# A change to a kernel

A Trainium2 kernel in Tile for eight cores. Each change is traced through the code before it is run; then its result is given, and at the end why.

## The inputs

From the reference program:

~~~python
kernel_name = 'mk_adj_preln_d4_adj_r2_2ba728'
~~~

The reference program's inputs, by name, type and shape, before any split over the cores:

~~~text
x: bfloat16 [4096, 128]
adj: bfloat16 [4096, 4096]
L0_gnn_W_in: bfloat16 [128, 128]
L0_gnn_W_out: bfloat16 [128, 128]
L1_gnn_W: bfloat16 [128, 128]
L1_gnn_b: bfloat16 [128]
L2_gnn_W: bfloat16 [128, 128]
L2_gnn_b: bfloat16 [128]
L3_gnn_W: bfloat16 [128, 128]
L3_gnn_b: bfloat16 [128]
~~~

## The kernel

This version passes the check below.

~~~python
from concourse import mybir
from concourse.masks import make_identity
BF = mybir.dt.bfloat16
F32 = mybir.dt.float32
ACT = mybir.ActivationFunctionType
ALU = mybir.AluOpType
EPS = 1e-5
NC_ = 8
T = 4
def input_shard_spec():
    rows = ("core_a", "core_b", "hbm")
    return {"adj": (rows, None), "x": (rows, None)}
def kernel(tc, ins, outs):
    nc = tc.nc
    out = outs[0]
    groups = [list(range(NC_))]
    with (
        tc.sbuf_pool(name="sb", bufs=1) as sb,
        tc.sbuf_pool(name="wk", bufs=4) as wk,
        tc.psum_pool(name="ps", bufs=2) as ps,
        tc.psum_pool(name="pz", bufs=1) as pz,
        tc.manual_schedule(
            engines={
                mybir.EngineType.PE, mybir.EngineType.SP, mybir.EngineType.Pool,
                mybir.EngineType.DVE, mybir.EngineType.Activation,
            }
        ),
    ):
        tab = sb.tile([128, 1], F32, name="tab")
        nc.vector.memset(tab[:], 0.0)
        nc.scalar.activation(tab[:], tab[:], ACT.Silu)
        x_bf = sb.tile([128, T, 128], BF, name="x_bf")
        nc.sync.dma_start(
            out=x_bf[:].rearrange("p (h s) f -> p h s f", h=2),
            in_=ins["x"][:, :].rearrange("(h p s) f -> p h s f", h=2, s=2),
        )
        w0 = sb.tile([128, 256], BF, name="w0")
        nc.scalar.dma_start(out=w0[:, 0:128], in_=ins["L0_gnn_W_in"][:, :])
        nc.scalar.dma_start(out=w0[:, 128:256], in_=ins["L0_gnn_W_out"][:, :])
        a = []
        for h in range(2):
            for cg in range(2):
                tiles = []
                for t in range(T):
                    t_ = sb.tile([128, 4, 256], BF, name=f"a{h}{cg}_{t}")
                    nc.sync.dma_start(
                        out=t_[:],
                        in_=ins["adj"][:, :].rearrange(
                            "(i p s) (c h j) -> i s h p c j", i=2, s=2, c=NC_, h=2
                        )[t // 2, t % 2, h, :, 4 * cg : 4 * cg + 4, :],
                    )
                    tiles.append(t_)
                a.append(tiles)
        w = []
        for l in (1, 2, 3):
            t_ = sb.tile([128, 128], BF, name=f"w{l}")
            nc.sync.dma_start(out=t_[:], in_=ins[f"L{l}_gnn_W"][:, :])
            w.append(t_)
        brow = sb.tile([128, 128], BF, name="brow")
        nc.gpsimd.memset(brow[:], 0.0)
        nc.sync.dma_start(out=brow[0:1, :], in_=ins["L1_gnn_b"][:].unsqueeze(0))
        bb = sb.tile([128, 3, 128], BF, name="bb")
        for k, l in enumerate((1, 2, 3)):
            nc.sync.dma_start(out=bb[:, k, :], in_=ins[f"L{l}_gnn_b"][:].unsqueeze(0).broadcast_to([128, 128]))
        warm = sb.tile([128, 512], BF, name="warm")
        nc.vector.memset(warm[:], 0.0)
        wps = pz.tile([128, 512], F32, name="wps", tag="z3")
        for k in range(8):
            nc.tensor.matmul(wps[:], warm[:, 0:128], warm[:], start=True, stop=True)
        idf = sb.tile([128, 128], F32, name="idf")
        make_identity(nc, idf[:])
        idb = sb.tile([128, 128], BF, name="idb")
        nc.vector.tensor_copy(idb[:], idf[:])
        e0 = sb.tile([128, 128], BF, name="e0")
        nc.vector.memset(e0[:], 0.0)
        nc.vector.memset(e0[0:1, :], 1.0)
        epsc = sb.tile([128, 1], F32, name="epsc")
        nc.vector.memset(epsc[:], EPS)
        mhalf = sb.tile([128, T], F32, name="mhalf")
        nc.vector.memset(mhalf[:], -0.5)
        xh = [sb.tile([128, 2, 128], F32, name=f"x{h}") for h in range(2)]
        xt = [xh[t // 2][:, t % 2, :] for t in range(T)]
        degp1_all = sb.tile([128, T], F32, name="degp1")
        degp1 = [degp1_all[:, t : t + 1] for t in range(T)]
        at_g = [sb.tile([128, 4, 512, 2], BF, name=f"at{g}") for g in range(4)]
        def at(c, jq, iq):
            return at_g[2 * (jq // 2) + c // 4][:, c % 4, iq * 128 : (iq + 1) * 128, jq % 2]
        def rstd(var, n, name, dp1=None):
            ve = wk.tile([128, n], F32, name=name + "v")
            if dp1 is None:
                nc.vector.tensor_scalar(ve[:], var, EPS, None, ALU.add)
            else:
                nc.vector.scalar_tensor_tensor(ve[:], var, EPS, dp1, ALU.add, ALU.mult)
            rs = wk.tile([128, n], F32, name=name)
            nc.gpsimd.tensor_tensor(rs[:], ve[:], mhalf[:, 0:n], ALU.pow)
            return rs
        def layernorm(src, dst, dp1=None):
            st = wk.tile([128, 6], F32, name="st")
            nc.vector.bn_stats(st[:], src)
            mv = wk.tile([128, 2], F32, name="mv")
            nc.vector.bn_aggr(mv[:], st[:])
            rs = rstd(mv[:, 1:2], 1, "rs", dp1)
            tmp = wk.tile([128, 128], F32, name="lt")
            nc.vector.tensor_scalar(tmp[:], src, mv[:, 0:1], 0.0, ALU.subtract, ALU.max)
            nc.gpsimd.tensor_scalar(dst[:], tmp[:], rs[:], 1.0, ALU.mult, ALU.mult)
        def transposes(g, t):
            a32 = a[g][t][:].rearrange("p c j -> p (c j)").bitcast(F32).rearrange("p (c q) -> p c q", c=4)
            tr = ps.tile([128, 4, 128], F32, name="tr", tag="tr")
            for c in range(4):
                nc.tensor.transpose(tr[:, c, :], a32[:, c, :], idf[:])
            at32 = at_g[g][:].rearrange("p c i v -> p (c i v)").bitcast(F32).rearrange("p (c i) -> p c i", c=4)
            nc.vector.tensor_copy(at32[:, :, t * 128 : (t + 1) * 128], tr[:])
        gi = sb.tile([128, T, 130], BF, name="gi")
        go = [sb.tile([128, 2, 130], BF, name=f"go{k}") for k in range(2)]
        for t_ in [gi] + go:
            nc.vector.memset(t_[:, :, 128:130], 1.0)
        st0 = sb.tile([128, T, 6], F32, name="st0")
        mv0 = sb.tile([128, T, 2], F32, name="mv0")
        for k in range(T):
            nc.vector.bn_stats(st0[:, k, :], x_bf[:, k, :])
        for k in range(T):
            nc.vector.bn_aggr(mv0[:, k, :], st0[:, k, :])
        rs0 = rstd(mv0[:, :, 1], T, "rs0")
        h0 = sb.tile([128, T, 128], BF, name="h0")
        for k in range(T):
            nc.vector.tensor_scalar(h0[:, k, :], x_bf[:, k, :], mv0[:, k, 0:1], 0.0, ALU.subtract, ALU.max)
        h0t_ps = pz.tile([128, T, 128], BF, name="h0t_ps", tag="z0")
        for t in range(T):
            nc.tensor.transpose(h0t_ps[:, t, :], h0[:, t, :], idb[:])
        h0t = [sb.tile([128, 2, 128], BF, name=f"h0t{k}") for k in range(2)]
        nc.scalar.copy(h0t[0][:], h0t_ps[:, 0:2, :])
        nc.vector.tensor_copy(h0t[1][:], h0t_ps[:, 2:4, :])
        go_ps = pz.tile([128, T, 128], F32, name="go_ps", tag="z1")
        gi_ps = pz.tile([128, T, 128], F32, name="gi_ps", tag="z2")
        def times_w0(g_ps, lo):
            for t in range(T):
                nc.tensor.matmul(
                    g_ps[:, t, :], h0t[t // 2][:, t % 2, :], w0[:, lo : lo + 128], start=True, stop=True
                )
        times_w0(go_ps, 128)
        for t in range(2):
            nc.scalar.activation(go[0][:, t, 0:128], go_ps[:, t, :], ACT.Copy, scale=rs0[:, t : t + 1])
        nc.vector.tensor_tensor(
            go[1][:, :, 0:128], go_ps[:, 2:4, :], rs0[:, 2:4].unsqueeze(2).broadcast_to([128, 2, 128]), ALU.mult
        )
        transposes(0, 0)
        times_w0(gi_ps, 0)
        for t in range(T):
            nc.scalar.activation(gi[:, t, 0:128], gi_ps[:, t, :], ACT.Copy, scale=rs0[:, t : t + 1])
        for t in range(T):
            nc.gpsimd.tensor_copy(xt[t], x_bf[:, t, :])
        gall = sb.tile([128, NC_, T, 130], BF, name="gall")
        pmsg = [sb.tile([128, NC_, 2, 130], BF, name=f"pmsg{h}") for h in range(2)]
        pall = [sb.tile([128, NC_, 2, 130], BF, name=f"pall{h}") for h in range(2)]
        hall = [[sb.tile([128, NC_, 128], BF, name=f"h{l}_{t}") for t in range(T)] for l in range(4)]
        hown = [[sb.tile([128, 128], BF, name=f"o{l}_{t}") for t in range(T)] for l in range(4)]
        fin = [sb.tile([128, NC_, 2, 128], BF, name=f"fin{h}") for h in range(2)]
        fown = [[sb.tile([128, 128], BF, name=f"fo{t}") for t in range(T)]][0]
        for h in range(2):
            nc.gpsimd.memset(pmsg[h][:, :, :, 129:130], 0.0)
        shared = [gall[:], pall[0][:], pall[1][:], fin[0][:], fin[1][:]] + [t_[:] for l in hall for t_ in l]
        with tc.collective(replica_groups=groups, shared_outs=shared, sems=23) as cc:
            sems = list(cc.sems)
            def gather(dst, src):
                s = sems.pop()
                inc = cc.remote_dma_broadcast_einops(dst, src, remote_sem=s, repeat="R p f -> S p R f")
                cc.wait_inc(s, inc, acquire=[dst])
            def exchange(dst, src):
                s = sems.pop()
                d, r = (t_[:].rearrange("p c a b -> p c (a b)") for t_ in (dst, src))
                inc = cc.remote_dma_broadcast_einops(d, r, remote_sem=s, rearrange="R P S F -> S P R F")
                cc.wait_inc(s, inc, acquire=[dst[:]])
            gather(gall[:].rearrange("p c t f -> p c (t f)"), gi[:].rearrange("p t f -> p (t f)"))
            acc = [pz.tile([128, 129], F32, name=f"acc{t}", tag=f"z{t}") for t in range(T)]
            def partials(g, k):
                h, c = g // 2, 4 * (g % 2) + k
                a4 = [t_[:, k].rearrange("p (q s) -> p q s", s=2) for t_ in a[g]]
                pp = ps.tile([128, 2, 129], F32, name="pp", tag="pp")
                for s in range(2):
                    for t in range(T):
                        nc.tensor.matmul(
                            pp[:, s, :], a4[t][:, :, s], go[t // 2][:, t % 2, 0:129], start=(t == 0), stop=(t == T - 1)
                        )
                nc.scalar.copy(pmsg[h][:, c, :, 0:129], pp[:])
                if c == NC_ - 1:
                    exchange(pall[h], pmsg[h])
            def a_gi(t, halfway=None):
                n = 0
                for jh in range(2):
                    for c in range(NC_):
                        for v in range(2):
                            jq = 2 * jh + v
                            nc.tensor.matmul(
                                acc[t][:], at(c, jq, t), gall[:, c, jq, 0:129], start=(n == 0), stop=(n == 31)
                            )
                            n += 1
                    if jh == 0 and halfway is not None:
                        halfway()
            def inv_deg(col, n, name):
                dg = wk.tile([128, n], F32, name=name + "g")
                nc.vector.tensor_copy(dg[:], col)
                dm = wk.tile([128, n], F32, name=name + "m")
                nc.vector.scalar_tensor_tensor(dm[:], dg[:], 0.0, dg[:], ALU.is_le, ALU.max)
                r = wk.tile([128, n], F32, name=name + "r")
                nc.vector.reciprocal(r[:], dm[:])
                return r, dg
            def col_part_0():
                for t in range(2):
                    sm = wk.tile([128, 130], F32, name="sm")
                    nc.vector.tensor_reduce(
                        sm[:], pall[0][:, :, t, :].rearrange("p r f -> p f r"), mybir.AxisListType.X, ALU.add
                    )
                    rc, _ = inv_deg(sm[:, 128:129], 1, "ce")
                    nc.vector.scalar_tensor_tensor(xt[t], sm[:, 0:128], rc[:], xt[t], ALU.mult, ALU.add)
            def col_part(h):
                sps = ps.tile([128, 2, 130], F32, name="sps", tag="tr")
                for r in range(NC_):
                    nc.tensor.matmul(
                        sps[:].rearrange("p t f -> p (t f)"), idb[:], pall[h][:, r, :, :].rearrange("p t f -> p (t f)"),
                        start=(r == 0), stop=(r == NC_ - 1),
                    )
                rc, _ = inv_deg(sps[:, :, 128], 2, "cd")
                for k in range(2):
                    t = 2 * h + k
                    nc.vector.scalar_tensor_tensor(
                        xt[t], sps[:, k, 0:128], rc[:, k : k + 1], xt[t], ALU.mult, ALU.add
                    )
            def row_part(t):
                rr, dg = inv_deg(acc[t][:, 128:129], 1, "rd")
                nc.vector.scalar_tensor_tensor(xt[t], acc[t][:, 0:128], rr[:], xt[t], ALU.mult, ALU.add)
                layernorm(xt[t], hown[0][t])
                gather(hall[0][t][:], hown[0][t][:])
                nc.vector.tensor_scalar(degp1[t], dg[:], 1.0, None, ALU.add)
            order = [(g, k) for g in range(4) for k in range(4)]
            for n in range(16):
                if n < 15:
                    transposes(*order[n + 1])
                partials(*order[n])
                if n == 13:
                    col_part_0()
            a_gi(0)
            row_part(0)
            a_gi(1)
            row_part(1)
            a_gi(2, lambda: col_part(1))
            row_part(2)
            a_gi(3)
            row_part(3)
            pending = []
            def tick():
                for p in list(pending):
                    p[0] -= 1
                    if p[0] <= 0:
                        pending.remove(p)
                        p[1]()
            def flush():
                while pending:
                    pending.sort(key=lambda p: p[0])
                    pending.pop(0)[1]()
            def start_steps(steps):
                for after, emit in steps:
                    if after == 0:
                        emit()
                    else:
                        pending.append([after, emit])
            def layer(l, blocks, own, finish):
                z, left = {}, {iq: T for iq in range(T)}
                for jq, iqs in blocks:
                    for iq in iqs:
                        if iq not in z:
                            z[iq] = pz.tile([128, 128], F32, name=f"z{iq}", tag=f"z{iq}")
                        left[iq] -= 1
                    for c in range(NC_):
                        for iq in iqs:
                            nc.tensor.matmul(
                                z[iq][:], hall[l][jq][:, c, :], at(c, jq, iq),
                                start=(left[iq] == T - 1 and c == 0),
                                stop=(left[iq] == 0 and c == NC_ - 1 and not own),
                            )
                            tick()
                    for iq in iqs:
                        if left[iq] == 0:
                            if own:
                                nc.tensor.matmul(z[iq][:], hown[l][iq][:], idb[:], start=False, stop=True)
                            start_steps(finish(iq, z[iq]))
            def norm_and_gather(l, iq):
                layernorm(xt[iq], hown[l][iq], degp1[iq])
                gather(hall[l][iq][:], hown[l][iq][:])
            def z_copy(z):
                zt = wk.tile([128, 128], BF, name="zt")
                nc.scalar.copy(zt[:], z[:])
                return zt
            def times_w(zt, k, iq, bias=False):
                zw = ps.tile([128, 128], F32, name="zw", tag=("tr", "pp")[iq % 2])
                if bias:
                    nc.tensor.matmul(zw[:], e0[:], brow[:], start=True, stop=False)
                nc.tensor.matmul(zw[:], zt[:], w[k][:], start=not bias, stop=True)
                return zw
            def tiles(iq, *names):
                return [wk.tile([128, 128], F32, name=n) for n in names]
            def norm_steps(t0, iq, l):
                st = wk.tile([128, 6], F32, name="st")
                mv = wk.tile([128, 2], F32, name="mv")
                ve = wk.tile([128, 1], F32, name="ve")
                rs = wk.tile([128, 1], F32, name="rs")
                tmp = wk.tile([128, 128], F32, name="lt")
                dst = hown[l][iq]
                def var_rstd():
                    nc.vector.scalar_tensor_tensor(ve[:], mv[:, 1:2], EPS, degp1[iq], ALU.add, ALU.mult)
                    nc.gpsimd.tensor_tensor(rs[:], ve[:], mhalf[:, 0:1], ALU.pow)
                def last():
                    nc.gpsimd.tensor_scalar(dst[:], tmp[:], rs[:], 1.0, ALU.mult, ALU.mult)
                    gather(hall[l][iq][:], dst[:])
                return [
                    (t0, lambda: nc.vector.bn_stats(st[:], xt[iq])),
                    (t0 + 5, lambda: nc.vector.bn_aggr(mv[:], st[:])),
                    (t0 + 8, var_rstd),
                    (t0 + 9, lambda: nc.vector.tensor_scalar(
                        tmp[:], xt[iq], mv[:, 0:1], 0.0, ALU.subtract, ALU.max)),
                    (t0 + 13, last),
                ]
            def norm_sqrt_steps(t0, iq, l):
                st = wk.tile([128, 6], F32, name="st")
                mv = wk.tile([128, 2], F32, name="mv")
                sd = wk.tile([128, 1], F32, name="sd")
                rs = wk.tile([128, 1], F32, name="rs")
                tmp = wk.tile([128, 128], F32, name="lt")
                dst = hown[l][iq]
                def root():
                    nc.scalar.activation(sd[:], mv[:, 1:2], ACT.Sqrt, bias=epsc[:], scale=1.0)
                    nc.vector.tensor_scalar(tmp[:], xt[iq], mv[:, 0:1], 0.0, ALU.subtract, ALU.max)
                def last():
                    nc.vector.tensor_scalar(dst[:], tmp[:], rs[:], dis[:, iq : iq + 1], ALU.mult, ALU.mult)
                    gather(hall[l][iq][:], dst[:])
                return [
                    (t0, lambda: nc.vector.bn_stats(st[:], xt[iq])),
                    (t0 + 5, lambda: nc.vector.bn_aggr(mv[:], st[:])),
                    (t0 + 8, root),
                    (t0 + 13, lambda: nc.vector.reciprocal(rs[:], sd[:])),
                    (t0 + 16, last),
                ]
            def w_steps(z, k, iq, bias=False):
                zt = wk.tile([128, 128], BF, name="zt")
                zw = ps.tile([128, 128], F32, name="zw", tag=("tr", "pp")[iq % 2])
                def mm():
                    if bias:
                        nc.tensor.matmul(zw[:], e0[:], brow[:], start=True, stop=False)
                    nc.tensor.matmul(zw[:], zt[:], w[k][:], start=not bias, stop=True)
                return zw, [(0, lambda: nc.scalar.copy(zt[:], z[:])), (8, mm)]
            def gcn_steps(zw, k, iq, dst):
                (y,) = tiles(iq, "y")
                return [
                    (9, lambda: nc.vector.scalar_tensor_tensor(
                        y[:], zw[:], dis[:, iq : iq + 1], bb[:, k, :], ALU.mult, ALU.add)),
                    (15, lambda: nc.vector.scalar_tensor_tensor(dst, y[:], 0.0, xt[iq], ALU.max, ALU.add)),
                ]
            def fin_1a(iq, z):
                zw, steps = w_steps(z, 0, iq)
                (zb,) = tiles(iq, "zb")
                def act():
                    nc.scalar.activation(hown[1][iq][:], zb[:], ACT.Silu)
                    gather(hall[1][iq][:], hown[1][iq][:])
                return steps + [
                    (9, lambda: nc.vector.tensor_tensor(zb[:], zw[:], bb[:, 0, :], ALU.add)),
                    (13, act),
                ]
            def fin_1b(iq, z):
                zw, steps = w_steps(z, 0, iq, bias=True)
                (sl,) = tiles(iq, "sl")
                def act():
                    nc.scalar.activation(sl[:], zw[:], ACT.Silu)
                    if iq == T - 1:
                        nc.scalar.activation(tab[:], epsc[:], ACT.Sqrt)
                return steps + [
                    (10, act),
                    (14, lambda: nc.vector.tensor_tensor(xt[iq], xt[iq], sl[:], ALU.add)),
                ] + norm_steps(19, iq, 2)
            def fin_2(iq, z):
                zw, steps = w_steps(z, 1, iq)
                return steps + gcn_steps(zw, 1, iq, xt[iq]) + norm_sqrt_steps(20, iq, 3)
            out_v = out[:, :].rearrange("(c h q s) f -> h q c s f", c=NC_, h=2, s=2)
            def fin_3(iq, z):
                zw, steps = w_steps(z, 2, iq)
                def send():
                    gather(fin[iq // 2][:, :, iq % 2, :], fown[iq][:])
                    if iq % 2 == 1:
                        nc.sync.dma_start(out=out_v[iq // 2], in_=fin[iq // 2][:])
                return steps + gcn_steps(zw, 2, iq, fown[iq][:]) + [(16, send)]
            ALL = (0, 1, 2, 3)
            layer(
                0,
                [(0, (0, 1)), (1, (0, 1)), (0, (2,)), (1, (2,)), (2, (0, 1)), (0, (3,)), (3, (0,)), (3, (1,)),
                 (2, (2,)), (3, (2,)), (1, (3,)), (2, (3,)), (3, (3,))],
                False, fin_1a,
            )
            dis = sb.tile([128, T], F32, name="dis")
            nc.gpsimd.tensor_tensor(dis[:], degp1_all[:], mhalf[:], ALU.pow)
            layer(
                1,
                [(0, (0, 1)), (1, (0, 1)), (2, (0, 1)), (3, (0,)), (3, (1,))]
                + [(jq, (iq,)) for iq in (2, 3) for jq in ALL],
                False, fin_1b,
            )
            layer(
                2,
                [(0, (0, 1)), (1, (0, 1)), (0, (2, 3)), (2, (0, 1)), (3, (0,)), (3, (1,)), (1, (2,)), (2, (2,)), (3, (2,)),
                 (1, (3,)), (2, (3,)), (3, (3,))],
                True, fin_2,
            )
            layer(
                3,
                [(0, (0, 1)), (1, (0, 1)), (0, (2,)), (1, (2,)), (2, (0, 1)), (2, (2,)), (3, (0,)), (3, (1,)),
                 (3, (2,))] + [(jq, (3,)) for jq in ALL],
                True, fin_3,
            )
            flush()
~~~

## The check

Each version is built for the chip and then run in the instruction-level simulator with its race detector on. The run must end, and the outputs must be finite and agree with the reference within bounds. A version can fail by a data race, a semaphore race, a deadlock, NaN or inf, wrong values, a read of memory that it has not written, or a refusal by the build. The simulator fills memory that was never written with NaN and refuses most reads of bytes that still belong to an earlier tile. Tile gives a tile its slot at its first write; tiles of one tag take their slots in the order in which the code first writes them, while other ready work may be reordered; a deadlock over slots is found when the kernel is built.

## Change 1, to the kernel above

~~~diff
--- before.py
+++ after.py
@@ -51,17 +51,6 @@
                     )
                     tiles.append(t_)
                 a.append(tiles)
-        w = []
-        for l in (1, 2, 3):
-            t_ = sb.tile([128, 128], BF, name=f"w{l}")
-            nc.sync.dma_start(out=t_[:], in_=ins[f"L{l}_gnn_W"][:, :])
-            w.append(t_)
-        brow = sb.tile([128, 128], BF, name="brow")
-        nc.gpsimd.memset(brow[:], 0.0)
-        nc.sync.dma_start(out=brow[0:1, :], in_=ins["L1_gnn_b"][:].unsqueeze(0))
-        bb = sb.tile([128, 3, 128], BF, name="bb")
-        for k, l in enumerate((1, 2, 3)):
-            nc.sync.dma_start(out=bb[:, k, :], in_=ins[f"L{l}_gnn_b"][:].unsqueeze(0).broadcast_to([128, 128]))
         warm = sb.tile([128, 512], BF, name="warm")
         nc.vector.memset(warm[:], 0.0)
         wps = pz.tile([128, 512], F32, name="wps", tag="z3")
@@ -82,9 +71,30 @@
         xt = [xh[t // 2][:, t % 2, :] for t in range(T)]
         degp1_all = sb.tile([128, T], F32, name="degp1")
         degp1 = [degp1_all[:, t : t + 1] for t in range(T)]
-        at_g = [sb.tile([128, 4, 512, 2], BF, name=f"at{g}") for g in range(4)]
+        at_lo = sb.tile([128, NC_, 4, T, 32, 2], BF, name="at_lo")
+        blk = sb.tile([128, NC_, 4, T, 32], F32, name="blk")
+        at_g = {g: sb.tile([128, 4, 512, 2], BF, name=f"at{g}") for g in (2, 3)}
         def at(c, jq, iq):
-            return at_g[2 * (jq // 2) + c // 4][:, c % 4, iq * 128 : (iq + 1) * 128, jq % 2]
+            if jq < 2:
+                return at_lo[:, c, :, iq, :, jq % 2]
+            return at_g[2 + c // 4][:, c % 4, iq * 128 : (iq + 1) * 128, jq % 2].rearrange("p (a r) -> p a r", a=4)
+        def pairs(g, t):
+            return a[g][t][:].rearrange("p c j -> p (c j)").bitcast(F32)
+        def block_transposes(g, t):
+            nc.vector.transpose(
+                blk[:, 4 * g : 4 * g + 4, :, t, :].rearrange("p c b r -> p (c b) r"),
+                pairs(g, t).rearrange("p (k r) -> p k r", r=32),
+            )
+        def block_moves():
+            lo32 = at_lo[:].rearrange("p c a t r v -> p (c a t r v)").bitcast(F32).rearrange(
+                "p (c a k) -> p c a k", c=NC_, a=4
+            )
+            for ia in range(4):
+                for ib in range(4):
+                    nc.sync.dma_start(
+                        out=lo32[32 * ib : 32 * ib + 32, :, ia, :],
+                        in_=blk[32 * ia : 32 * ia + 32, :, ib].rearrange("p c t r -> p c (t r)"),
+                    )
         def rstd(var, n, name, dp1=None):
             ve = wk.tile([128, n], F32, name=name + "v")
             if dp1 is None:
@@ -104,7 +114,7 @@
             nc.vector.tensor_scalar(tmp[:], src, mv[:, 0:1], 0.0, ALU.subtract, ALU.max)
             nc.gpsimd.tensor_scalar(dst[:], tmp[:], rs[:], 1.0, ALU.mult, ALU.mult)
         def transposes(g, t):
-            a32 = a[g][t][:].rearrange("p c j -> p (c j)").bitcast(F32).rearrange("p (c q) -> p c q", c=4)
+            a32 = pairs(g, t).rearrange("p (c q) -> p c q", c=4)
             tr = ps.tile([128, 4, 128], F32, name="tr", tag="tr")
             for c in range(4):
                 nc.tensor.transpose(tr[:, c, :], a32[:, c, :], idf[:])
@@ -143,10 +153,12 @@
         nc.vector.tensor_tensor(
             go[1][:, :, 0:128], go_ps[:, 2:4, :], rs0[:, 2:4].unsqueeze(2).broadcast_to([128, 2, 128]), ALU.mult
         )
-        transposes(0, 0)
-        times_w0(gi_ps, 0)
         for t in range(T):
-            nc.scalar.activation(gi[:, t, 0:128], gi_ps[:, t, :], ACT.Copy, scale=rs0[:, t : t + 1])
+            block_transposes(0, t)
+        def emit_gi():
+            times_w0(gi_ps, 0)
+            for t in range(T):
+                nc.scalar.activation(gi[:, t, 0:128], gi_ps[:, t, :], ACT.Copy, scale=rs0[:, t : t + 1])
         for t in range(T):
             nc.gpsimd.tensor_copy(xt[t], x_bf[:, t, :])
         gall = sb.tile([128, NC_, T, 130], BF, name="gall")
@@ -170,7 +182,6 @@
                 d, r = (t_[:].rearrange("p c a b -> p c (a b)") for t_ in (dst, src))
                 inc = cc.remote_dma_broadcast_einops(d, r, remote_sem=s, rearrange="R P S F -> S P R F")
                 cc.wait_inc(s, inc, acquire=[dst[:]])
-            gather(gall[:].rearrange("p c t f -> p c (t f)"), gi[:].rearrange("p t f -> p (t f)"))
             acc = [pz.tile([128, 129], F32, name=f"acc{t}", tag=f"z{t}") for t in range(T)]
             def partials(g, k):
                 h, c = g // 2, 4 * (g % 2) + k
@@ -184,18 +195,14 @@
                 nc.scalar.copy(pmsg[h][:, c, :, 0:129], pp[:])
                 if c == NC_ - 1:
                     exchange(pall[h], pmsg[h])
-            def a_gi(t, halfway=None):
-                n = 0
-                for jh in range(2):
-                    for c in range(NC_):
-                        for v in range(2):
-                            jq = 2 * jh + v
-                            nc.tensor.matmul(
-                                acc[t][:], at(c, jq, t), gall[:, c, jq, 0:129], start=(n == 0), stop=(n == 31)
-                            )
-                            n += 1
-                    if jh == 0 and halfway is not None:
-                        halfway()
+            def a_gi(t, jh):
+                for c in range(NC_):
+                    for v in range(2):
+                        jq = 2 * jh + v
+                        nc.tensor.matmul(
+                            acc[t][:], at(c, jq, t), gall[:, c, jq, 0:129],
+                            start=(jh == 1 and c == 0 and v == 0), stop=(jh == 0 and c == NC_ - 1 and v == 1),
+                        )
             def inv_deg(col, n, name):
                 dg = wk.tile([128, n], F32, name=name + "g")
                 nc.vector.tensor_copy(dg[:], col)
@@ -231,20 +238,42 @@
                 layernorm(xt[t], hown[0][t])
                 gather(hall[0][t][:], hown[0][t][:])
                 nc.vector.tensor_scalar(degp1[t], dg[:], 1.0, None, ALU.add)
-            order = [(g, k) for g in range(4) for k in range(4)]
-            for n in range(16):
-                if n < 15:
-                    transposes(*order[n + 1])
-                partials(*order[n])
-                if n == 13:
-                    col_part_0()
-            a_gi(0)
+            for k in range(4):
+                partials(0, k)
+                block_transposes(1, k)
+            block_moves()
+            w = []
+            for l in (1, 2, 3):
+                t_ = sb.tile([128, 128], BF, name=f"w{l}")
+                nc.sync.dma_start(out=t_[:], in_=ins[f"L{l}_gnn_W"][:, :])
+                w.append(t_)
+            brow = sb.tile([128, 128], BF, name="brow")
+            nc.gpsimd.memset(brow[:], 0.0)
+            nc.sync.dma_start(out=brow[0:1, :], in_=ins["L1_gnn_b"][:].unsqueeze(0))
+            bb = sb.tile([128, 3, 128], BF, name="bb")
+            for k, l in enumerate((1, 2, 3)):
+                nc.sync.dma_start(out=bb[:, k, :], in_=ins[f"L{l}_gnn_b"][:].unsqueeze(0).broadcast_to([128, 128]))
+            emit_gi()
+            gather(gall[:].rearrange("p c t f -> p c (t f)"), gi[:].rearrange("p t f -> p (t f)"))
+            for k in range(4):
+                partials(1, k)
+                transposes(2, k)
+            for k in range(4):
+                partials(2, k)
+                transposes(3, k)
+            col_part_0()
+            for k in range(4):
+                partials(3, k)
+            for t in range(T):
+                a_gi(t, 1)
+            a_gi(0, 0)
             row_part(0)
-            a_gi(1)
+            a_gi(1, 0)
             row_part(1)
-            a_gi(2, lambda: col_part(1))
+            col_part(1)
+            a_gi(2, 0)
             row_part(2)
-            a_gi(3)
+            a_gi(3, 0)
             row_part(3)
             pending = []
             def tick():
@@ -273,7 +302,7 @@
                     for c in range(NC_):
                         for iq in iqs:
                             nc.tensor.matmul(
-                                z[iq][:], hall[l][jq][:, c, :], at(c, jq, iq),
+                                z[iq][:].rearrange("p (a r) -> p a r", a=4), hall[l][jq][:, c, :], at(c, jq, iq),
                                 start=(left[iq] == T - 1 and c == 0),
                                 stop=(left[iq] == 0 and c == NC_ - 1 and not own),
                             )
~~~

### Trace

1. The hunks, in order.
- Hunk 1 removes the loads of `w`, `brow` and `bb` from their place after the adjacency loads.
- Hunk 2 replaces `at0` and `at1` with `at_lo` [128, 8, 4, 4, 32, 2] BF and `blk` [128, 8, 4, 4, 32] F32. `at_g` becomes a dict for 2 and 3, and `at()` returns [128, 4, 32]. It adds `pairs`, `block_transposes` and `block_moves`.
- Hunk 3 makes `transposes` read through `pairs`.
- Hunk 4 replaces `transposes(0, 0)` with four DVE block transposes and wraps the `gi` work in `emit_gi`.
- Hunk 5 removes the `gall` gather from its old place.
- Hunk 6 splits `a_gi` by `jh`, with new start and stop flags.
- Hunk 7 rewrites the main order and puts the weight loads and the gather there.
- Hunk 8 gives `z[iq]` a [128, 4, 32] view as matmul output.

2. Moved loads. Is any of `w`, `brow`, `bb` read before it is written? The readers that are called are `w_steps`, `gcn_steps` and `fin_1a`, all from `layer(...)` after the new loads. `brow` is memset on Pool and then row 0 is loaded on SP; both are accesses to one Tile tile, so the overlap is ordered. The names exist before the closures run.

3. Space. `at0` and `at1` held 2 x 8192 = 16384 bytes per partition. `at_lo` is 8·4·4·32·2·2 = 32768/2: 8·4·4·32 = 4096 pairs of 4 bytes, so 16384. `blk` is 4096·4 = 16384. Growth is 16384 bytes. The large tiles are: adjacency 32768, `at_lo` with `blk` and two `at_g` 49152, `hall` 32768, `gall`/`pmsg`/`pall` 24960, `fin` 8192, `hown` and `fown` 5120. These make 152960. The remaining `sb` tiles are near 12 KiB and `wk` is four slots of roughly 3 to 4 KiB. The sum is near 180 KiB against about 208 KiB usable, so it fits with a wide margin.

4. The block transpose on DVE. For g=0, t=0 the input `pairs(0,0)` is [128, 512] F32, viewed as [128, 16, 32] with k = 4c + b. The output `blk[:, 0:4, :, 0, :]` has c step 512 and b step 128; 4·128 = 512, so `(c b)` merges into 16 blocks of step 128. Shapes agree. The Trainium skill's VectorE page says this transpose works in 32x32 blocks only, which is what the code assumes: blk[32A+r', c, b, t, x] = pairs[32A+x, c, 32b+r']. Both operands are in SBUF, start at partition 0 and have 4-byte alignment. Could the F32 view harm BF pairs, such as a pair whose word is subnormal? Data is only moved and the output dtype is the input's; no arithmetic is asked for. The Trainium skill does not list the transpose's dtypes, which leaves a small risk of refusal.

5. The block moves. First trip ia=0, ib=0: `lo32[0:32, :, 0, :]` from `blk[0:32, :, 0]`. Middle trip ia=1, ib=2: `lo32[64:96, :, 1, :]` from `blk[32:64, :, 2]`. Last: partitions 96:128, a=3, from 96:128, b=3. Each is [32, 8, 128] on both sides, with 512-byte runs. The partition is dim 0 on both sides, so the warning about later dims stepping partitions does not apply. For ia=1, ib=2, source partition 32+r' holds the pair q = 64+r' of row i = 32+x; it lands at partition 64+r', a=1, r=x. That is partition q, column i = 32a+r, as wanted. The 16 targets (ib, ia) cover all of `lo32` once: no byte unwritten, none written twice.

6. Does `at()` name the right element? Old `at_g[g][:, c%4, iq*128+i, v]` held adjacency row i of tile iq, column 2q+v of half h. New `at_lo[:, c, :, iq, :, jq % 2]` has c from `4*g : 4*g+4`, g in 0 and 1, which is h=0, and jq < 2 means h=0. The flattened (a r) order is i. For jq of 2 or 3, `at_g[2 + c // 4]` equals the old `2*(jq//2) + c//4`. Equal in both halves.

7. Who orders the moves? The DVE writes all of `blk` for g=0 in the four calls before the gather section and for g=1 in the `partials(0, k)` loop; `block_moves()` follows. Tile waits for the RAW on `blk` and for each of the 16 DMAs before a matmul reads `at_lo`. SP blocks until `block_transposes(1, 3)` is done; that needs `a[1][3]`, whose load is earlier on SP. The DVE needs nothing that SP issues afterwards. No cycle.

8. PE stationary operand in `a_gi`: `at_lo` slice [128, 4, 32] with steps 256 and 2, 128 columns in all. The output `acc[t][:]` is [128, 129] and the moving operand [128, 129]. The Trainium skill's SBUF page says an operand is a start and step/count pairs up to 4-D, with partitions from dim 0 only; this holds. In `layer` the moving operand is [128, 4, 32] and the output is viewed the same way; 128 columns is inside one bank. The later `hown` matmul writes `z[iq][:]` flat to the same bytes. The column order a·32+r equals the flat order.

9. Accumulation. For t=0, `a_gi(0, 1)` starts with c=0, v=0 (start true), runs 16 matmuls with stop false, and the 16 of `a_gi(0, 0)` end at c=7, v=1 with stop true: 32 in total. In between, `acc1` to `acc3` open in their own banks z1 to z3, so no `first_mm` clears another's bits. `sps` sits in a `tr` bank of `ps`. The group of `acc2` stays open past `col_part(1)` without sharing a bank.

10. Slots of `pz`. z2: `gi_ps` is first written in `emit_gi`, before `acc2` in `a_gi(2, 1)`, and read by ACT in between. z0: `h0t_ps` is read before `acc0`. z1: `go_ps` is read by ACT and DVE earlier. z3: `wps`, then `acc3`. Layer 0's `z{iq}` tiles come after `row_part` reads `acc`. `tr` and `pp` have two slots each, and each PE write into a reused slot waits for DVE or ACT reads already earlier in those queues.

11. Could an engine queue form a cycle? On DVE, `col_part_0` waits for `pall[0]`, sent after `partials(1, 3)`, whose inputs are PE and ACT work placed earlier. `transposes(3, 3)` is ahead of it on DVE, so PE is not held by it. `partials(3, k)` needs only ACT. PE then waits for `gall`, sent after `emit_gi`. `col_part(1)` waits for `pall[1]`, sent after `partials(3, 3)`, already earlier on PE. Each core follows the same order, so no cross-core wait is inverted.

12. Semaphores: 1 for `gall`, 2 exchanges, 16 for `hall`, 4 for `fin` make 23, matching `sems=23`. The gather of `gall` still pops first, since the first exchange comes at g=1, k=3. Every use has its own semaphore.

13. Values read by the residual. `xt` copies on Pool stay earlier than `col_part_0`. Tiles 2 and 3 get `col_part(1)` before `row_part(2)`. `degp1` is written in `row_part` as before. `pmsg` column 129 is still memset before any exchange.

14. Weighing. No ordering, index or slot fault was found. The riskiest new access is the read of `at_lo` by PE in `a_gi(t, 0)`; it is closed by the 16 DMA writes in `block_moves()`, which cover the tile once and are emitted earlier. What remains is a possible refusal of the F32 block transpose or of the 3-D stationary operand, neither of which a printed rule forbids. The forecast is that the version passes.

Verdict before the run: it passes the check (chance of passing: 77 in 100).

### Result

The version was refused by the build.

~~~text
AssertionError: matmul: the stationary operand (lhsT) lowers to [[8192, 128], [256, 4], [2, 32]], which must be a [K, M] pattern with exactly one free dimension (got 3 dims including the partition dim); slice or rearrange lhsT so its free dims merge (the compiler back end: "RHS AP can only have one free dimension")
~~~

## Trying a fix

The message refuses a stationary operand lowered to [[8192, 128], [256, 4], [2, 32]]. A row of `at_lo` has 8·4·4·32·2 = 8192 elements, so this is `at_lo[:, c, :, iq, :, jq % 2]`, read in `a_gi(0, 0)`. The change's layout puts T between a and r: a steps 4·32·2 = 256 while 32 columns of step 2 span 64, so two free dimensions remain. `at_g` has steps 64 and 2, which merge; its matmuls come earlier and were not named. The repair must make the 128 columns one run of step 2. Storing row i contiguously, as in `at_g`, does so. `blk` then needs (c t) outside b, so both sides of a move stay [32, 32, 32]; each block transpose splits by c, and `z` can be flat again.

~~~diff
--- before.py
+++ after.py
@@ -72,21 +72,20 @@
         degp1_all = sb.tile([128, T], F32, name="degp1")
         degp1 = [degp1_all[:, t : t + 1] for t in range(T)]
-        at_lo = sb.tile([128, NC_, 4, T, 32, 2], BF, name="at_lo")
-        blk = sb.tile([128, NC_, 4, T, 32], F32, name="blk")
+        at_lo = sb.tile([128, NC_, 512, 2], BF, name="at_lo")
+        blk = sb.tile([128, NC_ * T, 4, 32], F32, name="blk")
         at_g = {g: sb.tile([128, 4, 512, 2], BF, name=f"at{g}") for g in (2, 3)}
         def at(c, jq, iq):
             if jq < 2:
-                return at_lo[:, c, :, iq, :, jq % 2]
-            return at_g[2 + c // 4][:, c % 4, iq * 128 : (iq + 1) * 128, jq % 2].rearrange("p (a r) -> p a r", a=4)
+                return at_lo[:, c, iq * 128 : (iq + 1) * 128, jq % 2]
+            return at_g[2 + c // 4][:, c % 4, iq * 128 : (iq + 1) * 128, jq % 2]
         def pairs(g, t):
             return a[g][t][:].rearrange("p c j -> p (c j)").bitcast(F32)
         def block_transposes(g, t):
-            nc.vector.transpose(
-                blk[:, 4 * g : 4 * g + 4, :, t, :].rearrange("p c b r -> p (c b) r"),
-                pairs(g, t).rearrange("p (k r) -> p k r", r=32),
-            )
+            src = pairs(g, t).rearrange("p (k r) -> p k r", r=32)
+            for c in range(4):
+                nc.vector.transpose(blk[:, (4 * g + c) * T + t, :, :], src[:, 4 * c : 4 * c + 4, :])
         def block_moves():
-            lo32 = at_lo[:].rearrange("p c a t r v -> p (c a t r v)").bitcast(F32).rearrange(
-                "p (c a k) -> p c a k", c=NC_, a=4
+            lo32 = at_lo[:].rearrange("p c i v -> p (c i v)").bitcast(F32).rearrange(
+                "p (k a r) -> p k a r", a=4, r=32
             )
             for ia in range(4):
@@ -94,5 +93,5 @@
                     nc.sync.dma_start(
                         out=lo32[32 * ib : 32 * ib + 32, :, ia, :],
-                        in_=blk[32 * ia : 32 * ia + 32, :, ib].rearrange("p c t r -> p c (t r)"),
+                        in_=blk[32 * ia : 32 * ia + 32, :, ib, :],
                     )
         def rstd(var, n, name, dp1=None):
@@ -303,5 +302,5 @@
                         for iq in iqs:
                             nc.tensor.matmul(
-                                z[iq][:].rearrange("p (a r) -> p a r", a=4), hall[l][jq][:, c, :], at(c, jq, iq),
+                                z[iq][:], hall[l][jq][:, c, :], at(c, jq, iq),
                                 start=(left[iq] == T - 1 and c == 0),
                                 stop=(left[iq] == 0 and c == NC_ - 1 and not own),
~~~

Every stationary `at(...)` slice is now one free dimension of 128 columns at step 2. The index k = 4c + t agrees in `blk` and `lo32`, and the 16 moves still cover `at_lo` once. Tile sizes are unchanged. The block transposes grow from 8 to 32 and the moves use 128-byte runs instead of 512, with three dimensions on each side. A later fault hidden by the build refusal, above all in the reordered schedule, is the main risk; passing is likely. Chance of passing: 80 in 100.

The patched version passed the check.

The run confirms that a stationary slice with one mergeable free dimension is accepted and that the relaid bytes and the reordered schedule pass; the patched version was not run on a chip. The patch cures the fault for the check and keeps the change's block transposes and moves. It gives up the single block transpose per tile (8 become 32) and the 512-byte runs. No run tested the flat `z[iq][:]` alone, and the message did not concern it. The text before the patch says that the columns must form one run of step 2; the message asks only for one free dimension and names no required step.

## Why change 1 failed

The rule comes from the message: a stationary operand is a [K, M] pattern with exactly one free dimension, counted after dims that merge are merged. Two dims merge when the outer step equals the inner count times the inner step. Before the change, every `at(...)` was a slice `iq * 128 : (iq + 1) * 128` of `at_g`, one run of 128 columns at a single step, and that protected `a_gi`. In `layer`, `at(...)` is the moving operand, which the message does not concern.

On a chip. The build refuses this version, so no program exists and nothing reaches a chip.

The trace in hindsight. Step 8 is the deciding step. It computed the right steps, "[128, 4, 32] with steps 256 and 2", then closed with "an operand is a start and step/count pairs up to 4-D". That describes operands in general; it does not grant a stationary operand several free dims. The warning in the code was that the old lhsT was one slice of 128 columns, while the new one was indexed around T and kept two dims.

Step 14 named "the 3-D stationary operand" as a possible refusal, then discounted it because no printed rule forbids it; the absence of a rule did not settle the point. Its other doubt, the F32 block transpose, is not borne out: the patched version keeps `nc.vector.transpose` on F32 and passes. Step 7 says that "The DVE needs nothing that SP issues afterwards". That holds for the block transposes that `block_moves()` waits for, but not for the whole kernel: the DVE later reads `bb`, whose loads SP issues after the moves. Those reads come after the block transposes, so "No cycle" stands. The 152960 bytes of step 3 and the 23 semaphores of step 12 recount correctly.

To carry over. When a relayout changes the slice used as a matmul's lhsT, compute the steps of its free dims and check that they merge into one (outer step equal to inner count times inner step). A general operand limit does not show that the stationary operand may have more.
